# A change to a kernel

A Trainium2 kernel in Tile for eight cores. Each change is traced through the code before it is run; then its result is given, and at the end why.

## The inputs

From the reference program:

~~~python
kernel_name = 'mk_xattn_ffn_d1_seqx_r2_d8ec2c'
~~~

The reference program's inputs, by name, type and shape, before any split over the cores:

~~~text
x: bfloat16 [8, 100, 512]
ctx_1024: bfloat16 [8, 722, 512]
L0_xattn_in_proj_w: bfloat16 [1536, 512]
L0_xattn_in_proj_b: bfloat16 [1536]
L0_xattn_out_proj_w: bfloat16 [512, 512]
L0_xattn_out_proj_b: bfloat16 [512]
L0_xattn_wq: bfloat16 [512, 512]
L0_xattn_bq: bfloat16 [512]
L0_xattn_wk: bfloat16 [512, 512]
L0_xattn_bk: bfloat16 [512]
L0_xattn_wv: bfloat16 [512, 512]
L0_xattn_bv: bfloat16 [512]
L0_xattn_w1: bfloat16 [2048, 512]
L0_xattn_b1: bfloat16 [2048]
L0_xattn_w2: bfloat16 [512, 2048]
L0_xattn_b2: bfloat16 [512]
L0_xattn_g1: bfloat16 [512]
L0_xattn_be1: bfloat16 [512]
L0_xattn_g2: bfloat16 [512]
L0_xattn_be2: bfloat16 [512]
L0_xattn_g3: bfloat16 [512]
L0_xattn_be3: bfloat16 [512]
L0_ffn_Wg: bfloat16 [512, 8]
L0_ffn_w1: bfloat16 [512, 2048]
L0_ffn_w2: bfloat16 [2048, 512]
~~~

## The kernel

This version passes the check below.

~~~python
from concourse import mybir
import concourse.bass as bass
BF = mybir.dt.bfloat16
F32 = mybir.dt.float32
ACT = mybir.ActivationFunctionType
ALU = mybir.AluOpType
AX = mybir.AxisListType
T = 100
M = 722
D = 512
KD = 4
EPS = 1e-05
SCALE = 1.0 / (512.0 ** 0.5)
ALL = ("core_a", "core_b", "hbm")
GROUPS = [list(range(8))]
MB = [(b * 128, 128 if b < 5 else 82) for b in range(6)]
ROWS = [
    ("in_proj_b", 12),
    ("out_proj_b", 4),
    ("bv", 4),
    ("g1", 4),
    ("be1", 4),
    ("g2", 4),
    ("be2", 4),
    ("b1", 16),
    ("b2", 4),
    ("g3", 4),
    ("be3", 4),
]
def input_shard_spec():
    return {
        "x": (ALL, None, None),
        "ctx_1024": (ALL, None, None),
        "L0_xattn_out_proj_w": (ALL, None),
        "L0_xattn_wq": (None, ("core_a", "core_b")),
        "L0_xattn_wk": (None, "hbm"),
        "L0_xattn_wv": (ALL, None),
        "L0_xattn_w1": (ALL, None),
        "L0_xattn_w2": (None, ALL),
    }
def kernel(tc, ins, outs):
    with (
        tc.sbuf_pool(name="sb", bufs=1) as sb,
        tc.psum_pool(name="ps", bufs=1) as ps,
        tc.manual_schedule(engines={mybir.EngineType.PE}),
    ):
        body(tc, ins, outs[0], sb, ps)
def body(tc, ins, out, sb, ps):
    nc = tc.nc
    V, S, G, PE = nc.vector, nc.scalar, nc.gpsimd, nc.tensor
    def tile(shape, dt, name):
        return sb.tile(shape, dt, name=name)
    def acc(name):
        return (
            ps.tile([128, 256], F32, name=name + "A", tag="accA", bufs=1),
            ps.tile([128, 256], F32, name=name + "B", tag="accB", bufs=1),
        )
    def mm(name, dt=F32):
        return ps.tile([128, 512 if dt == F32 else 1024], dt, name=name, tag="mm", bufs=4)
    def pre(name, dt=F32):
        return ps.tile([128, 512 if dt == F32 else 1024], dt, name=name, tag="pre", bufs=2)
    def W(nm):
        return ins["L0_xattn_" + nm]
    def after(dma, ins_):
        tc.add_manual_dep(dma.ins, ins_.ins.name, mybir.DependencyInfo(mybir.DependencyClass.Sync, mybir.DependencyReason.DATA), reason="dma order")
    ident_f = tile([128, 128], F32, "ident_f")
    G.memset(ident_f[:], 0.0)
    G.affine_select(out=ident_f[:], in_=ident_f[:], compare_op=ALU.not_equal, fill=1.0, base=0,
                    pattern=[[-1, 128]], channel_multiplier=1)
    warm = tile([128, 512], BF, "warm")
    V.memset(warm[:], 0.0)
    epst = tile([128, 1], F32, "epst")
    V.memset(epst[:], EPS)
    ident = tile([128, 128], BF, "ident")
    V.tensor_copy(ident[:], ident_f[:])
    x_sb = tile([T, D], BF, "x_sb")
    nc.sync.dma_start(out=x_sb[:], in_=ins["x"].rearrange("b t d -> (b t) d"))
    inw = W("in_proj_w").rearrange("(m k p) d -> m p k d", m=3, p=128)
    wo_sh = tile([64, D], BF, "wo_sh")
    nc.sync.dma_start(out=wo_sh[:], in_=W("out_proj_w")[:, :])
    wv_s = tile([128, KD, D], BF, "wv_s")
    nc.sync.dma_start(out=wv_s[:], in_=inw[2])
    wq_s = tile([128, KD, D], BF, "wq_s")
    nc.sync.dma_start(out=wq_s[:], in_=inw[0])
    wk_sh = tile([128, KD, 256], BF, "wk_sh")
    nc.sync.dma_start(out=wk_sh[:], in_=W("wk").rearrange("(p k) d -> p k d", p=128))
    wq_c = tile([128, KD, 128], BF, "wq_c")
    nc.sync.dma_start(out=wq_c[:], in_=W("wq").rearrange("(p k) d -> p k d", p=128))
    wk_s = tile([128, KD, D], BF, "wk_s")
    nc.sync.dma_start(out=wk_s[:], in_=inw[1])
    wv_sh = tile([64, D], BF, "wv_sh")
    nc.sync.dma_start(out=wv_sh[:], in_=W("wv")[:, :])
    wg = tile([128, KD, 8], BF, "wg")
    vecs, row, nrow = {}, {}, {}
    for grp, names in (("a", ROWS[:1]), ("b", ROWS[1:])):
        n = sum(c for _, c in names)
        vt = tile([n, 128], BF, "vecs" + grp)
        r = 0
        for nm, c in names:
            row[nm] = (grp, r)
            G.dma_start(out=vt[r : r + c, :], in_=W(nm).rearrange("(r c) -> r c", c=128))
            r += c
        vecs[grp], nrow[grp] = vt, n
        if grp == "a":
            bq_x = tile([128, KD], BF, "bq_x")
            G.dma_start(out=bq_x[:], in_=W("bq").rearrange("(p k) -> p k", k=KD))
    G.dma_start(out=wg[:], in_=ins["L0_ffn_Wg"].rearrange("(k p) d -> p k d", p=128))
    for i in range(8):
        if i % 8 == 0:
            wps = pre("wps%d" % i)
        PE.matmul(wps[:, :], warm[:, 0:128], warm[:, :], start=True, stop=True)
    m1 = tile([128, 258], BF, "m1")
    e1 = tile([128, 8, 258], BF, "e1")
    m2a = tile([128, 258], BF, "m2a")
    e2a = tile([128, 8, 258], BF, "e2a")
    m2b = tile([128, 256], BF, "m2b")
    e2b = tile([128, 8, 256], BF, "e2b")
    m3 = tile([128, KD * 256], BF, "m3")
    e3 = tile([128, 8, KD * 256], BF, "e3")
    m4 = tile([128, 2 * D], BF, "m4")
    e4 = tile([128, 8, 2 * D], BF, "e4")
    fin = [tile([T, 256], BF, "fin%d" % h) for h in range(2)]
    eo = [tile([T, 8, 256], BF, "eo%d" % h) for h in range(2)]
    pairs = [(e1, m1), (e2a, m2a), (e2b, m2b), (e3, m3), (e4, m4), (eo[0], fin[0]), (eo[1], fin[1])]
    with tc.collective(replica_groups=GROUPS, shared_outs=[e[:] for e, _ in pairs], sems=len(pairs)) as cc:
        def bcast(i):
            dst, src = pairs[i]
            inc = cc.remote_dma_broadcast_einops(dst[:], src[:], remote_sem=cc.sems[i], repeat="R p f -> S p R f")
            cc.wait_inc(cc.sems[i], inc, acquire=[dst[:]])
        vT_f, vT_b = {}, {}
        def load_cols(grp):
            n = nrow[grp]
            p = pre("vps" + grp, BF)
            PE.transpose(p[:, 0:n], vecs[grp][:, :], ident[0:n, 0:n])
            vT_f[grp] = tile([128, n], F32, "vTf" + grp)
            V.tensor_copy(vT_f[grp][:], p[:, 0:n])
            if grp == "a":
                vT_b[grp] = tile([128, n], BF, "vTb" + grp)
                V.tensor_copy(vT_b[grp][:], p[:, 0:n])
        def vT(nm, k):
            g, r = row[nm]
            return vT_f[g][:, r + k : r + k + 1]
        def sel(nm, k):
            g, r = row[nm]
            n = nrow[g]
            return ident[0:n, r + k : r + k + 1].to_broadcast([n, T])
        def add_row(dst, nm, start=False, stop=False):
            g, _ = row[nm]
            for k in range(KD):
                PE.matmul(dst[k // 2][0:T, (k % 2) * 128 : (k % 2) * 128 + 128], sel(nm, k), vecs[g][:, :],
                          start=start and k % 2 == 0, stop=stop and k % 2 == 1)
        def add_xT(dst, xT):
            for k in range(KD):
                PE.matmul(dst[k // 2][0:T, (k % 2) * 128 : (k % 2) * 128 + 128], xT[:, k, :], ident[:, :],
                          start=False, stop=False)
        def ln_stats(srcs, nm):
            st = tile([T, len(srcs), 6], F32, "st" + nm)
            mv = tile([T, 2], F32, "mv" + nm)
            rs = tile([T, 1], F32, "rs" + nm)
            for i, s in enumerate(srcs):
                V.bn_stats(st[:, i, :], s)
            V.bn_aggr(mv[:], st[:].rearrange("p a b -> p (a b)"))
            S.activation(out=rs[:], in_=mv[:, 1:2], func=ACT.Ln, bias=epst[0:T, :])
            S.activation(out=rs[:], in_=rs[:], func=ACT.Exp, scale=-0.5)
            return mv, rs
        def normalize(srcs, mv, rs, nm):
            n = tile([T, D], BF, "n" + nm)
            nmr = tile([T, 1], F32, "nmr" + nm)
            V.scalar_tensor_tensor(out=nmr[:], in0=mv[:, 0:1], scalar=-1.0, in1=rs[:], op0=ALU.mult, op1=ALU.mult)
            S.activation(out=n[:, 256:512], in_=srcs[1], func=ACT.Identity, bias=nmr[:], scale=rs[:])
            V.tensor_scalar(out=n[:, 0:256], in0=srcs[0], scalar1=mv[:, 0:1], scalar2=rs[:],
                            op0=ALU.subtract, op1=ALU.mult)
            return n
        def transpose_n(n, nm, g=None, b=None):
            dst = tile([128, KD, T], BF, "T" + nm)
            for h in range(2):
                p = mm("pT%s%d" % (nm, h), BF)
                for j in range(2):
                    k = 2 * h + j
                    PE.transpose(p[:, j * T : (j + 1) * T], n[:, k * 128 : (k + 1) * 128], ident[0:T, 0:T])
                if g is None:
                    src = p[:, 0 : 2 * T].rearrange("p (a b) -> p a b", a=2)
                    if h == 0:
                        V.tensor_copy(dst[:, 0:2, :], src)
                    else:
                        S.copy(dst[:, 2:4, :], src)
                else:
                    for j in range(2):
                        k = 2 * h + j
                        src = p[:, j * T : (j + 1) * T]
                        if h == 0:
                            V.tensor_scalar(out=dst[:, k, :], in0=src, scalar1=vT(g, k), scalar2=vT(b, k),
                                            op0=ALU.mult, op1=ALU.add)
                        else:
                            S.activation(out=dst[:, k, :], in_=src, func=ACT.Identity, scale=vT(g, k), bias=vT(b, k))
            return dst
        def proj_T(lhs, rhs, nm, evac):
            dst = tile([128, KD, T], BF, nm)
            for h in range(2):
                p = mm("p%s%d" % (nm, h))
                for j in range(2):
                    o = 2 * h + j
                    for k in range(KD):
                        PE.matmul(p[:, j * T : (j + 1) * T], lhs(k, o), rhs[:, k, :], start=(k == 0), stop=(k == KD - 1))
                evac(dst, p, h)
            return dst
        def evac_affine(scale, bias):
            def f(dst, p, h):
                for j in range(2):
                    o = 2 * h + j
                    src = p[:, j * T : (j + 1) * T]
                    if h == 0:
                        V.tensor_scalar(out=dst[:, o, :], in0=src, scalar1=scale, scalar2=bias(o), op0=ALU.mult, op1=ALU.add)
                    else:
                        S.activation(out=dst[:, o, :], in_=src, func=ACT.Identity, bias=bias(o), scale=scale)
            return f
        def evac_scale(dst, p, h):
            src = p[:, 0 : 2 * T].rearrange("p (a b) -> p a b", a=2)
            if h == 0:
                V.tensor_scalar(out=dst[:, 0:2, :], in0=src, scalar1=SCALE, scalar2=None, op0=ALU.mult)
            else:
                S.mul(dst[:, 2:4, :], src, SCALE)
        xh = [x_sb[:, 0:256], x_sb[:, 256:512]]
        mv0, rs0 = ln_stats([x_sb[:]], "0")
        t_n = normalize(xh, mv0, rs0, "0")
        load_cols("a")
        G.memset(m1[:, 256:258], 0.0)
        pwo = pre("pwo", BF)
        for k in range(KD):
            PE.transpose(pwo[:, k * 64 : (k + 1) * 64], wo_sh[:, k * 128 : (k + 1) * 128], ident[0:64, 0:64])
        woT = tile([128, KD, 64], BF, "woT")
        V.tensor_copy(woT[:], pwo[:, 0:256].rearrange("p (k f) -> p k f", k=KD))
        tT = transpose_n(t_n, "0")
        pb = pre("pb")
        for b in range(KD):
            for k in range(KD):
                PE.matmul(pb[:, b * 64 : (b + 1) * 64], wv_s[:, k, b * 128 : (b + 1) * 128], woT[:, k, :],
                          start=(k == 0), stop=(k == KD - 1))
        V.tensor_copy(m1[:, 0:256], pb[:, 0:256])
        pc = pre("pc")
        for k in range(KD):
            PE.matmul(pc[0:64, 0:1], woT[:, k, :], vT_b["a"][:, 8 + k : 9 + k], start=(k == 0), stop=(k == KD - 1))
        m1_done = V.tensor_copy(m1[0:64, 256:257], pc[0:64, 0:1])
        bcast(0)
        mem = tile([128, 6, D], BF, "mem")
        ctx = ins["ctx_1024"].rearrange("b m d -> (b m) d")
        dm = nc.sync.dma_start(out=mem[:, 0:5, :], in_=ctx[0:640, :].rearrange("(k p) d -> p k d", p=128))
        after(dm, m1_done)
        nc.sync.dma_start(out=mem[0:82, 5, :], in_=ctx[640:722, :])
        w1_sh = tile([128, 2, D], BF, "w1_sh")
        nc.sync.dma_start(out=w1_sh[:], in_=W("w1").rearrange("(k p) d -> p k d", p=128))
        w2_sh = tile([128, KD, 256], BF, "w2_sh")
        nc.sync.dma_start(out=w2_sh[:], in_=W("w2").rearrange("(k p) d -> p k d", p=128))
        wqT = tile([128, KD, D], BF, "wqT")
        for b in range(KD):
            p = mm("pwq%d" % b, BF)
            for k in range(KD):
                PE.transpose(p[:, k * 128 : (k + 1) * 128], wq_s[:, k, b * 128 : (b + 1) * 128], ident[:])
            if b % 2 == 0:
                V.tensor_copy(wqT[:, b, :], p[:, 0:512])
            else:
                S.copy(wqT[:, b, :], p[:, 0:512])
        qT = proj_T(lambda k, o: wqT[:, k, o * 128 : (o + 1) * 128], tT, "qT", evac_affine(1.0, lambda o: vT("in_proj_b", o)))
        pa = pre("pa")
        for k in range(KD):
            PE.matmul(pa[:, 0:256], wq_c[:, k, :], wk_sh[:, k, :], start=(k == 0), stop=(k == KD - 1))
        for j in range(2):
            for k in range(KD):
                PE.matmul(pa[:, 256 + j : 257 + j], wk_sh[:, k, j * 128 : (j + 1) * 128], bq_x[:, k : k + 1],
                          start=(k == 0), stop=(k == KD - 1))
        V.tensor_copy(m2a[:], pa[:, 0:258])
        bcast(1)
        gT = proj_T(lambda k, o: wk_s[:, k, o * 128 : (o + 1) * 128], qT, "gT", evac_scale)
        pwv = pre("pwv", BF)
        for k in range(KD):
            PE.transpose(pwv[:, k * 64 : (k + 1) * 64], wv_sh[:, k * 128 : (k + 1) * 128], ident[0:64, 0:64])
        V.tensor_copy(m2b[:], pwv[:, 0:256])
        bcast(2)
        psc = mm("psc")
        for k in range(KD):
            PE.matmul(psc[0:T, 0:T], gT[:, k, :], tT[:, k, :], start=(k == 0), stop=(k == KD - 1))
        nmx = tile([T, 1], F32, "nmx")
        V.tensor_reduce(out=nmx[:], in_=psc[0:T, 0:T], axis=AX.X, op=ALU.max, negate=True)
        p_sb = tile([T, T], BF, "p_sb")
        rsum = tile([T, 1], F32, "rsum")
        S.activation(out=p_sb[:], in_=psc[0:T, 0:T], func=ACT.Exp, bias=nmx[:], accum_out=rsum[:])
        rinv = tile([T, 1], F32, "rinv")
        V.reciprocal(rinv[:], rsum[:])
        dg = tile([T, T], BF, "dg")
        V.tensor_scalar(out=dg[:], in0=ident[0:T, 0:T], scalar1=rinv[:], scalar2=None, op0=ALU.mult)
        load_cols("b")
        a_sa = acc("a_sa")
        add_row(a_sa, "out_proj_b", start=True)
        for h in range(2):
            PE.matmul(a_sa[h][0:T, :], ident[0:T, 0:T], t_n[:, h * 256 : (h + 1) * 256], start=False, stop=False)
        ppt = mm("ppt")
        PE.matmul(ppt[0:T, 0:T], p_sb[:], dg[:], start=True, stop=True)
        pT = tile([T, T], BF, "pT")
        V.tensor_copy(pT[:], ppt[0:T, 0:T])
        ptb = mm("ptb")
        for k in range(KD):
            PE.matmul(ptb[0:T, :], tT[:, k, :], e1[:, :, k * 64 : (k + 1) * 64], start=(k == 0), stop=False)
        for R in range(8):
            PE.matmul(ptb[0:T, R * 64 : (R + 1) * 64], e1[:, R, 256:257].to_broadcast([128, T]), ident[:, 0:64],
                      start=False, stop=(R == 7))
        tB = tile([T, D], BF, "tB")
        S.copy(tB[:], ptb[0:T, :])
        for h in range(2):
            PE.matmul(a_sa[h][0:T, :], pT[:], tB[:, h * 256 : (h + 1) * 256], start=False, stop=True)
        pg3 = (pre("pg3a"), pre("pg3b"))
        gb3 = tile([T, D], F32, "gb3")
        add_row(pg3, "g3", start=True, stop=True)
        pxb = pre("pxb")
        for h in range(2):
            S.copy(gb3[:, h * 256 : (h + 1) * 256], pg3[h][0:T, 0:256])
        xb = tile([T, D], F32, "xb")
        pxb = (pre("pxa"), pre("pxb"))
        add_row(pxb, "be3", start=True)
        for h in range(2):
            PE.matmul(pxb[h][0:T, 0:256], ident[0:T, 0:T], x_sb[:, h * 256 : (h + 1) * 256], start=False, stop=True)
            S.copy(xb[:, h * 256 : (h + 1) * 256], pxb[h][0:T, 0:256])
        sa = [a_sa[h][0:T, :] for h in range(2)]
        mv1, rs1 = ln_stats(sa, "1")
        n1 = normalize(sa, mv1, rs1, "1")
        memT = tile([128, KD, M], BF, "memT")
        for k in range(KD):
            p = pre("pmT%d" % k, BF)
            for b, (o, n) in enumerate(MB):
                PE.transpose(p[:, o : o + n], mem[0:n, b, k * 128 : (k + 1) * 128], ident[0:n, 0:n])
            if k % 2 == 0:
                V.tensor_copy(memT[:, k, :], p[:, 0:M])
            else:
                S.copy(memT[:, k, :], p[:, 0:M])
        x1T = transpose_n(n1, "1", "g1", "be1")
        p = pre("pw1", BF)
        for k in range(KD):
            for j in range(2):
                PE.transpose(p[:, k * 256 + j * 128 : k * 256 + j * 128 + 128], w1_sh[:, j, k * 128 : (k + 1) * 128], ident[:])
        V.tensor_copy(m3[:], p[:, :])
        bcast(3)
        p = pre("pw2", BF)
        for j in range(2):
            for k in range(KD):
                PE.transpose(p[:, j * 512 + k * 128 : j * 512 + k * 128 + 128], w2_sh[:, k, j * 128 : (j + 1) * 128], ident[:])
        m4_done = V.tensor_copy(m4[:], p[:, :])
        bcast(4)
        f1 = tile([128, KD, 2048], BF, "f1")
        f1_src = ins["L0_ffn_w1"].rearrange("(k p) f -> p k f", p=128)
        f2 = tile([128, 16, D], BF, "f2")
        f2_src = ins["L0_ffn_w2"].rearrange("(k p) f -> p k f", p=128)
        for h in range(2):
            d = nc.sync.dma_start(out=f1[:, :, h * 1024 : (h + 1) * 1024], in_=f1_src[:, :, h * 1024 : (h + 1) * 1024])
            after(d, m4_done)
        for h in range(4):
            d = nc.sync.dma_start(out=f2[:, h * 4 : (h + 1) * 4, :], in_=f2_src[:, h * 4 : (h + 1) * 4, :])
            after(d, m4_done)
        rcs = tile([128, 2, 2], F32, "rcs")
        V.tensor_scalar(out=rcs[:], in0=e2a[:, 0:2, 256:258], scalar1=SCALE, scalar2=None, op0=ALU.mult)
        cT = proj_T(lambda k, o: e2a[:, 2 * k + o // 2, (o % 2) * 128 : (o % 2) * 128 + 128], x1T, "cT",
                    evac_affine(SCALE, lambda o: rcs[:, o // 2, o % 2 : o % 2 + 1]))
        CH = [(0, 384), (384, 338)]
        pcs = []
        mx = tile([T, 2], F32, "mx")
        for c, (o, n) in enumerate(CH):
            p = mm("pcs%d" % c)
            for k in range(KD):
                PE.matmul(p[0:T, 0:n], cT[:, k, :], memT[:, k, o : o + n], start=(k == 0), stop=(k == KD - 1))
            V.tensor_reduce(out=mx[:, c : c + 1], in_=p[0:T, 0:n], axis=AX.X, op=ALU.max)
            pcs.append(p)
        a_ca = acc("a_ca")
        add_row(a_ca, "bv", start=True)
        add_xT(a_ca, x1T)
        nmx2 = tile([T, 1], F32, "nmx2")
        V.tensor_reduce(out=nmx2[:], in_=mx[:], axis=AX.X, op=ALU.max, negate=True)
        pe = tile([T, M], BF, "pe")
        sm = tile([T, 2], F32, "sm")
        for c, (o, n) in enumerate(CH):
            S.activation(out=pe[:, o : o + n], in_=pcs[c][0:T, 0:n], func=ACT.Exp, bias=nmx2[:], accum_out=sm[:, c : c + 1])
        rsum2 = tile([T, 1], F32, "rsum2")
        V.tensor_tensor(out=rsum2[:], in0=sm[:, 0:1], in1=sm[:, 1:2], op=ALU.add)
        V.reciprocal(rsum2[:], rsum2[:])
        dg2 = tile([T, T], BF, "dg2")
        V.tensor_scalar(out=dg2[:], in0=ident[0:T, 0:T], scalar1=rsum2[:], scalar2=None, op0=ALU.mult)
        peT = tile([128, 6, T], BF, "peT")
        for h in range(2):
            p = mm("ppe%d" % h)
            for j in range(3):
                o, n = MB[3 * h + j]
                PE.matmul(p[0:n, j * T : (j + 1) * T], pe[:, o : o + n], dg2[:], start=True, stop=True)
            if h == 0:
                V.tensor_copy(peT[:, 0:3, :], p[:, 0 : 3 * T].rearrange("p (a b) -> p a b", a=3))
            else:
                S.copy(peT[:, 3:5, :], p[:, 0 : 2 * T].rearrange("p (a b) -> p a b", a=2))
                S.copy(peT[0:82, 5, :], p[0:82, 2 * T : 3 * T])
        uT = tile([128, KD, T], BF, "uT")
        for h in range(2):
            p = mm("puT%d" % h)
            for j in range(2):
                d = 2 * h + j
                for b, (o, n) in enumerate(MB):
                    PE.matmul(p[:, j * T : (j + 1) * T], mem[0:n, b, d * 128 : (d + 1) * 128], peT[0:n, b, :],
                              start=(b == 0), stop=(b == 5))
            src = p[:, 0 : 2 * T].rearrange("p (a b) -> p a b", a=2)
            if h == 0:
                V.tensor_copy(uT[:, 0:2, :], src)
            else:
                S.copy(uT[:, 2:4, :], src)
        for h in range(2):
            for k in range(KD):
                PE.matmul(a_ca[h][0:T, :], uT[:, k, :], e2b[:, 4 * h : 4 * h + 4, k * 64 : (k + 1) * 64], start=False,
                          stop=(k == KD - 1))
        ca = [a_ca[h][0:T, :] for h in range(2)]
        mv2, rs2 = ln_stats(ca, "2")
        n2 = normalize(ca, mv2, rs2, "2")
        x2T = transpose_n(n2, "2", "g2", "be2")
        def ffn_up(lhs, rhs, nm, bias):
            h = tile([128, 16, T], BF, "h" + nm)
            for q in range(8):
                p = mm("ph%s%d" % (nm, q))
                for j in range(2):
                    f = 2 * q + j
                    for k in range(KD):
                        PE.matmul(p[:, j * T : (j + 1) * T], lhs(k, f), rhs[:, k, :], start=(k == 0), stop=(k == KD - 1))
                if bias is None:
                    src = p[:, 0 : 2 * T].rearrange("p (a b) -> p a b", a=2)
                    if q % 2 == 0:
                        V.tensor_scalar(out=h[:, 2 * q : 2 * q + 2, :], in0=src, scalar1=0.0, scalar2=None, op0=ALU.max)
                    else:
                        S.activation(out=h[:, 2 * q : 2 * q + 2, :], in_=src, func=ACT.Relu)
                else:
                    for j in range(2):
                        f = 2 * q + j
                        src = p[:, j * T : (j + 1) * T]
                        if q % 2 == 0:
                            V.tensor_scalar(out=h[:, f, :], in0=src, scalar1=vT(bias, f), scalar2=0.0, op0=ALU.add, op1=ALU.max)
                        else:
                            S.activation(out=h[:, f, :], in_=src, func=ACT.Relu, bias=vT(bias, f))
            return h
        def ffn_down(dst, h, rhs, start):
            for hh in range(2):
                for f in range(16):
                    PE.matmul(dst[hh][0:T, :], h[:, f, :], rhs(f, hh), start=start and f == 0, stop=(f == 15))
        h1 = ffn_up(lambda k, f: e3[:, f // 2, k * 256 + (f % 2) * 128 : k * 256 + (f % 2) * 128 + 128], x2T, "1", "b1")
        a_ff = acc("a_ff")
        add_row(a_ff, "b2", start=True)
        add_xT(a_ff, x2T)
        ffn_down(a_ff, h1, lambda f, hh: e4[:, f // 2, (f % 2) * 512 + hh * 256 : (f % 2) * 512 + hh * 256 + 256], False)
        ff = [a_ff[h][0:T, :] for h in range(2)]
        mv3, rs3 = ln_stats(ff, "3")
        z = tile([T, D], F32, "z")
        xn = tile([T, D], F32, "xn")
        for h in range(2):
            c = slice(h * 256, (h + 1) * 256)
            V.scalar_tensor_tensor(out=z[:, c], in0=ff[h], scalar=mv3[:, 0:1], in1=gb3[:, c], op0=ALU.subtract, op1=ALU.mult)
        for h in range(2):
            c = slice(h * 256, (h + 1) * 256)
            V.scalar_tensor_tensor(out=xn[:, c], in0=z[:, c], scalar=rs3[:], in1=xb[:, c], op0=ALU.mult, op1=ALU.add)
        xnh = [xn[:, 0:256], xn[:, 256:512]]
        mv4, rs4 = ln_stats([xn[:]], "4")
        n4 = normalize(xnh, mv4, rs4, "4")
        n4T = transpose_n(n4, "4")
        h2 = ffn_up(lambda k, f: f1[:, k, f * 128 : (f + 1) * 128], n4T, "2", None)
        plg = pre("plg")
        for k in range(KD):
            PE.matmul(plg[0:T, 0:8], n4T[:, k, :], wg[:, k, :], start=(k == 0), stop=(k == KD - 1))
        top = tile([T, 8], F32, "top")
        V.max(top[:], plg[0:T, 0:8])
        nm0 = tile([T, 1], F32, "nm0")
        V.tensor_scalar(out=nm0[:], in0=top[:, 0:1], scalar1=-1.0, scalar2=None, op0=ALU.mult)
        ex = tile([T, 8], F32, "ex")
        es = tile([T, 1], F32, "es")
        S.activation(out=ex[:], in_=top[:], func=ACT.Exp, bias=nm0[:], accum_out=es[:])
        V.reciprocal(es[:], es[:])
        g12 = tile([T, 2], F32, "g12")
        V.tensor_scalar(out=g12[:], in0=ex[:, 0:2], scalar1=es[:], scalar2=None, op0=ALU.mult)
        den = tile([T, 1], F32, "den")
        V.tensor_tensor(out=den[:], in0=g12[:, 0:1], in1=g12[:, 1:2], op=ALU.add)
        V.tensor_scalar(out=den[:], in0=den[:], scalar1=1.1920929e-07, scalar2=None, op0=ALU.max)
        V.reciprocal(den[:], den[:])
        V.tensor_scalar(out=g12[:], in0=g12[:], scalar1=den[:], scalar2=None, op0=ALU.mult)
        cw = tile([T, 1], F32, "cw")
        V.tensor_tensor(out=cw[:], in0=g12[:, 0:1], in1=g12[:, 1:2], op=ALU.add)
        a_y = acc("a_y")
        ffn_down(a_y, h2, lambda f, hh: f2[:, f, hh * 256 : (hh + 1) * 256], True)
        for h in range(2):
            c = slice(h * 256, (h + 1) * 256)
            V.scalar_tensor_tensor(out=fin[h][:], in0=a_y[h][0:T, :], scalar=cw[:], in1=xn[:, c], op0=ALU.mult, op1=ALU.add)
            bcast(5 + h)
            nc.sync.dma_start(out=out.rearrange("b t d -> t b d")[:, :, c], in_=eo[h][:])
~~~

## The check

Each version is built for the chip and then run in the instruction-level simulator with its race detector on. The run must end, and the outputs must be finite and agree with the reference within bounds. A version can fail by a data race, a semaphore race, a deadlock, NaN or inf, wrong values, a read of memory that it has not written, or a refusal by the build. The simulator fills memory that was never written with NaN and refuses most reads of bytes that still belong to an earlier tile. Tile gives a tile its slot at its first write; tiles of one tag take their slots in the order in which the code first writes them, while other ready work may be reordered; a deadlock over slots is found when the kernel is built. The race detector takes semaphore waits and drains, with what follows from them, as order. Queue order serves between TensorE's matmuls and transposes, except in the row-tile case below; on another engine it does not order a compute instruction's write after an earlier compute instruction's read, whatever the distance. It also counts as data races, when nothing orders them, two engines on one PSUM bank and 32-partition quadrant, reads included; two matmuls from different row tiles of one tiling mode into one bank and quadrant; and two Pool instructions in which different Q7 cores both read or both write the same 16 partitions, the cores being counted from each operand's start partition. A wait on an engine's compute instruction covers its earlier compute instructions. Most reads of SBUF or PSUM bytes last written under another tensor's name are refused, padding included.

## Change 1, to the kernel above

~~~diff
--- before.py
+++ after.py
@@ -69,8 +69,6 @@
                     pattern=[[-1, 128]], channel_multiplier=1)
     warm = tile([128, 512], BF, "warm")
     V.memset(warm[:], 0.0)
-    epst = tile([128, 1], F32, "epst")
-    V.memset(epst[:], EPS)
     ident = tile([128, 128], BF, "ident")
     V.tensor_copy(ident[:], ident_f[:])
     x_sb = tile([T, D], BF, "x_sb")
@@ -110,6 +108,7 @@
             wps = pre("wps%d" % i)
         PE.matmul(wps[:, :], warm[:, 0:128], warm[:, :], start=True, stop=True)
     m1 = tile([128, 258], BF, "m1")
+    V.memset(m1[:, 256:258], 0.0)
     e1 = tile([128, 8, 258], BF, "e1")
     m2a = tile([128, 258], BF, "m2a")
     e2a = tile([128, 8, 258], BF, "e2a")
@@ -160,8 +159,7 @@
             for i, s in enumerate(srcs):
                 V.bn_stats(st[:, i, :], s)
             V.bn_aggr(mv[:], st[:].rearrange("p a b -> p (a b)"))
-            S.activation(out=rs[:], in_=mv[:, 1:2], func=ACT.Ln, bias=epst[0:T, :])
-            S.activation(out=rs[:], in_=rs[:], func=ACT.Exp, scale=-0.5)
+            G.tensor_scalar(out=rs[:], in0=mv[:, 1:2], scalar1=EPS, scalar2=-0.5, op0=ALU.add, op1=ALU.pow)
             return mv, rs
         def normalize(srcs, mv, rs, nm):
             n = tile([T, D], BF, "n" + nm)
@@ -224,7 +222,6 @@
         mv0, rs0 = ln_stats([x_sb[:]], "0")
         t_n = normalize(xh, mv0, rs0, "0")
         load_cols("a")
-        G.memset(m1[:, 256:258], 0.0)
         pwo = pre("pwo", BF)
         for k in range(KD):
             PE.transpose(pwo[:, k * 64 : (k + 1) * 64], wo_sh[:, k * 128 : (k + 1) * 128], ident[0:64, 0:64])
~~~

### Trace

1. The hunks, in order.
 - Setup: removes the tile `epst` ([128,1] F32) and its memset of EPS on Vector.
 - After `m1 = tile(...)`: adds `V.memset(m1[:, 256:258], 0.0)` on Vector, in SBUF, 128 partitions by 2 BF columns.
 - `ln_stats`: two Scalar activations (Ln with bias `epst`, Exp with scale -0.5) become one `G.tensor_scalar`, reading `mv[:, 1:2]` and writing `rs` ([100,1] F32), with add then pow.
 - After `load_cols("a")`: removes `G.memset(m1[:, 256:258], 0.0)`.
 No PSUM bank, pool tag or semaphore index is named by any hunk.

2. Is `epst` still read anywhere? Its only reader was `bias=epst[0:T, :]` in `ln_stats`, removed in the same diff. The constant `EPS` remains at module level and is now `scalar1=EPS`. No dangling name.

3. The m1 memset. `m1` is created on the line just before, so the name exists. Columns 256:258 on all 128 partitions receive zero. Later `m1_done = V.tensor_copy(m1[0:64, 256:257], pc[0:64, 0:1])` overwrites partitions 0..63 of column 256, and `V.tensor_copy(m1[:, 0:256], pb[:, 0:256])` fills the rest. `bcast(0)` sends `src[:]`, 258 columns. Coverage: 0..255 from pb; 256 partitions 0..63 from pc; 256 partitions 64..127 and column 257 from the memset. Every byte is written under `m1`.

4. Could the memset land after the pc copy? Both write column 256 and both are on Vector, which the manual schedule does not cover (`engines={mybir.EngineType.PE}`). Tile tracks write-after-write per tile, so the memset, earlier in the code, stays ahead of the copy. Vector is a strict FIFO according to the Trainium skill's PSUM page, and the copy is further delayed by a PE matmul that needs `woT` and `vT_b`. The broadcast follows `m1_done` through its read of the whole tile, so the earlier Vector writes are covered by the wait. With bufs=1 and a separate name, m1 has its own slot. Closed by Tile's tracked write-after-write between the memset and the copy.

5. Are the memset's operands legal? A BF SBUF write at byte 512 of the row is aligned to 2 and to 4. Its Vector neighbours touch `ident` and `x_sb` statistics, other tiles. Nothing reads m1 in between.

6. The pow on Pool: memory. `mv` and `rs` are `tile(...)`, from the `sb` pool, so SBUF. In `ln_stats`, PSUM sources such as `a_sa`, `a_ca`, `a_ff` enter only `V.bn_stats`, still on Vector. The ban on Pool access to PSUM is not met.

7. Pool: arithmetic. op0 add: var + 1e-05. op1 pow with -0.5: (var+eps)^-0.5, the same value as exp(-0.5*ln(var+eps)). The order is right: scalar1 with op0, scalar2 with op1. Variance is non-negative, so the base is at least about 1e-05 and the power is at most about 316; no NaN. Immediates are fp32, and in and out are F32. Is pow an operation Pool accepts? The Trainium skill does not say; `ALU.pow` appears nowhere else in the printed code. It describes elementwise `tensor_scalar`-type work on GPSIMD only as slower. A refusal is thus a residual risk, not something the lines show.

8. Pool: ordering. For `mv0`: `V.bn_aggr(mv[:])` writes, Pool waits on Vector, then `normalize` reads `rs` on Vector in `nmr` and in `tensor_scalar`, and on Scalar as `scale=rs[:]`. All are tracked tile dependencies outside the PE manual schedule. Call "3" reads `rs3` in the `xn` step, call "4" `rs4` in `normalize`. Five calls, names 0 to 4, each its own tiles: no reuse of slots.

9. Pool: Q7 cores. Input and output both start at partition 0 and span 100, so core k reads and writes only 16k..16k+15. The prior Pool instructions are `affine_select` and memset on `ident_f` from partition 0, and DMA issues. The next `rs` instruction touches different tiles. No cross-core overlap appears.

10. Shared port: Pool's read may block against a two-input Vector op; that is delay, not a race. Could a cycle arise? `rs` needs only `mv`, which needs `bn_stats`; Pool's queue otherwise holds early DMAs and the broadcasts. Which queue issues `remote_dma_broadcast_einops` is not shown. If it is Pool, `bcast(4)` precedes the `rs2` operation in the code and depends on `m4`, which does not depend on `rs2`. `bcast(3)` needs only `w1_sh`. Likewise `bcast(5)` follows `rs4`. No backward dependency forms.

11. Removed Scalar work: Ln and Exp go away, and the remaining Exp, Identity and Relu do not depend on them. `m1` no longer waits on Pool, a lost wait with no other consumer.

12. Weighing. No certain fault is found. The riskiest new access is `rs` written by Pool and read by Scalar and Vector, closed by Tile's tracked dependency on `rs[:]`; the open point is the build's acceptance of pow on Pool. The forecast is a pass.

Verdict before the run: it passes the check (chance of passing: 85 in 100).

### Result

The version was refused by the build.

~~~text
AssertionError: tensor_scalar on nc.gpsimd: op0=add and op1=pow must each be one of bypass, add, subtract, mult, max, min, is_equal, is_gt, is_ge, is_le, is_lt, the Pool engine's TENSOR_SCALAR op set (neuron-cc: NCC_IXCG966 "Instruction engine check failed (Pool)"; a bit-vector op pair is a Vector-engine-only form there, NCC_IBIR766). not_equal and the bit-vector ops run on nc.vector.tensor_scalar; divide, pow, mod and abs_max on neither engine's tensor_scalar
~~~

## Why change 1 failed

Another version passed the same check. Against the failing version (the hunks that bear on the fault; 3 others are left out):

~~~diff
--- before.py
+++ after.py
@@ -69,6 +69,8 @@
                     pattern=[[-1, 128]], channel_multiplier=1)
     warm = tile([128, 512], BF, "warm")
     V.memset(warm[:], 0.0)
+    mhalf = tile([128, 1], F32, "mhalf")
+    V.memset(mhalf[:], -0.5)
     ident = tile([128, 128], BF, "ident")
     V.tensor_copy(ident[:], ident_f[:])
     x_sb = tile([T, D], BF, "x_sb")
@@ -159,7 +159,8 @@
             for i, s in enumerate(srcs):
                 V.bn_stats(st[:, i, :], s)
             V.bn_aggr(mv[:], st[:].rearrange("p a b -> p (a b)"))
-            G.tensor_scalar(out=rs[:], in0=mv[:, 1:2], scalar1=EPS, scalar2=-0.5, op0=ALU.add, op1=ALU.pow)
+            V.tensor_scalar(out=mv[:, 1:2], in0=mv[:, 1:2], scalar1=EPS, scalar2=None, op0=ALU.add)
+            G.tensor_tensor(out=rs[:], in0=mv[:, 1:2], in1=mhalf[0:T, :], op=ALU.pow)
             return mv, rs
         def normalize(srcs, mv, rs, nm):
             n = tile([T, D], BF, "n" + nm)
~~~

The change replaces the two Scalar activations in `ln_stats` by `G.tensor_scalar(out=rs[:], in0=mv[:, 1:2], scalar1=EPS, scalar2=-0.5, op0=ALU.add, op1=ALU.pow)`. The message states the deciding rule: on `nc.gpsimd`, both ops of a `tensor_scalar` must come from a list of eleven, bypass, add, subtract, mult, max, min and the five comparisons is_equal, is_gt, is_ge, is_le, is_lt. `add` is in the list and `pow` is not, so the assertion fires while the kernel is being built, likely at the first call, `ln_stats([x_sb[:]], "0")`, since the same line serves all five calls. The message adds that pow is on neither engine's `tensor_scalar`, so moving the line to Vector alone would not help.

The repair splits the line. `V.tensor_scalar(... scalar1=EPS, scalar2=None, op0=ALU.add)` adds EPS in place on Vector, and `G.tensor_tensor(out=rs[:], in0=mv[:, 1:2], in1=mhalf[0:T, :], op=ALU.pow)` takes the power on Pool as a two-tensor instruction, with `mhalf` memset to -0.5 supplying the exponent. This version passed, so the builder takes pow there. It is a cure: the unlisted pair is gone and (var + EPS)^-0.5 is still what is computed.

On a chip. The build refuses this version, so no program exists and nothing reaches a chip.

The trace in hindsight. Step 7 went wrong. It asked "Is pow an operation Pool accepts?", answered that the Trainium skill does not say, noted that `ALU.pow` occurs nowhere else in the printed code, and left it as "a residual risk". The arithmetic was checked with care, the legality of the op pair on that engine was not settled, and step 12 still forecast a pass, which the verdict put at 85 in 100. Its remark that such work is only slower on GPSIMD is off too: elementwise work with one input runs there at roughly line rate. The printed line shows the engine `G`, the form `tensor_scalar` and the pair `add`, `pow`; with the rule in the message, that alone decides the case.

Step 11 is right that Scalar keeps Exp, Identity and Relu, and only the five Ln and five Exp calls of `ln_stats` disappear. Its claim that the remaining work does not depend on them is false: the Identity in `normalize` takes `scale=rs[:]`, which the removed Exp wrote and the Pool line was to write instead. Step 10's "`bcast(3)` needs only `w1_sh`" is false as well: the transposes into `pw1` also read `ident`, and in the manual order on PE they follow those of `n1`, which needs `rs1`; that operation comes earlier in the code, so there is still no cycle. Step 4's strict order on Vector is queue order, which the check does not always take as order; the tracked dependency is what serves there. No second fault was named.

To carry over. When a change moves arithmetic to `nc.gpsimd` as a `tensor_scalar`, check each of op0 and op1 against that engine's list for that instruction form; here `pow` is refused in `tensor_scalar` while the passing version has it in Pool's `tensor_tensor`.
